# A change to a kernel

A Trainium2 kernel in raw Bass. Each change is traced through the code before it is run; then its result is given, and at the end why.

## The inputs

From the reference program:

~~~python
kernel_name = 'mk_vit_tower_cls_d1_tok_img768_r4_cedf85'
~~~

The reference program's inputs, by name, type and shape:

~~~text
x: float32 [2, 3, 64, 64]
cls_tok: float32 [1, 1, 192]
L0_tok_W0: float32 [64, 48]
L0_tok_b0: float32 [64]
L0_tok_W1: float32 [64, 192]
L0_tok_b1: float32 [64]
L0_tok_W2: float32 [64, 768]
L0_tok_b2: float32 [64]
L0_tok_Wf: float32 [192, 192]
L0_tok_bf: float32 [192]
L0_tok_idx0: int32 [4096]
L0_tok_idx1: int32 [1024]
L0_tok_idx2: int32 [256]
L0_attn_Wq: float32 [192, 192]
L0_attn_bq: float32 [192]
L0_attn_Wk: float32 [192, 192]
L0_attn_bk: float32 [192]
L0_attn_Wv: float32 [192, 192]
L0_attn_bv: float32 [192]
L0_ffn_gate_weight: float32 [8, 192]
L0_ffn_gate_bias: float32 [8]
L0_ffn_w1: float32 [8, 128, 192]
L0_ffn_w2: float32 [8, 192, 128]
L0_ffn_w3: float32 [8, 128, 192]
L0_ffn_sw1: float32 [128, 192]
L0_ffn_sw2: float32 [192, 128]
L0_ffn_sw3: float32 [128, 192]
~~~

## The kernel

This version passes the check below. Parts that the changes do not touch are left out, as marked.

~~~python
from contextlib import ExitStack
import concourse.bass as bass
from concourse import mybir
F32 = mybir.dt.float32
F32R = mybir.dt.float32r
BF16 = mybir.dt.bfloat16
I32 = mybir.dt.int32
ALU = mybir.AluOpType
ACT = mybir.ActivationFunctionType
AX = mybir.AxisListType
P = 128
B = 2
CH = 3
D = 192
D2 = D - P
NH = 12
HD = D // NH
E = 8
INTER = 128
GROUPS = 4
GP = 16
TOK = 256
CLS = TOK
N = TOK + 2
CHUNKS = TOK // P
NPIX = 4096
LOW = 16
# ... lines 28 to 30 left out
EMB = 64
TOK1, TOK2 = 64, 16
F1, F2 = 12, 48
EPS = 1e-5
SCALE = HD ** -0.5
FAR = 1e30
GATE = 2 * INTER * (E + 1)
WFF = GATE + E
RAW = WFF // 4
K_STACK = 96
PT_RING = 4
UNITS = CHUNKS * NH // 2
LAG = 4
AHEAD = 8
LOG_EXP = "natural_log_exp_and_others"
def build(nc, t, out):
    ctx = ExitStack()
    with ctx:
        def sb(name, shape, dt=F32):
            return ctx.enter_context(nc.sbuf_tensor(name, shape, dt))
        class Signals:
            def __init__(self):
                self.made = {}
            def __call__(self, name):
                if name not in self.made:
                    self.made[name] = ctx.enter_context(nc.semaphore(name))
                return self.made[name]
# ... lines 58 to 68 left out
        class Carve:
            def __init__(self):
                self.at = 0
            def __call__(self, shape, dt=F32):
# ... lines 73 to 83 left out
                return tile.rearrange(f"p ({' '.join(names)}) -> p {' '.join(names)}", **sizes) \
                    if len(names) > 1 else tile
        early, late = Carve(), Carve()
        pix = early([P, 2, ROWS0])
        pix_rest = early([P, 2, 2, ROWS0])
# ... lines 89 to 106 left out
        ident = sb("ident", [P, P])
        hres = sb("hres", [P, B, 3, D])
        logvar = sb("logvar", [P, 3])
        stats = sb("stats", [P, 3, 6])
        meanvar = sb("meanvar", [P, 3, 2])
        rstd = sb("rstd", [P, 3])
        xn = sb("xn", [P, 3, D + D2])
        xt = sb("xt", [P, B, 3, N], F32R)
        w_raw = sb("w_raw", [P, 2, RAW])
# ... lines 116 to 121 left out
        bias_v = sb("bias_v", [P, D])
        qk = sb("qk", [P, B, 4, N])
        qk_part = sb("qk_part", [P, 4, 2, N], F32R)
        q_stack = sb("q_stack", [P, B, NH, N], F32R)
# ... lines 126 to 128 left out
        blockmask = sb("blockmask", [NH, D])
        q_cls = sb("q_cls", [P, 2, NH])
        k_cls = sb("k_cls", [P, 2, NH])
        v_cls = sb("v_cls", [NH, D])
        v_block = sb("v_block", [K_STACK, NH, 32])
        negmax = sb("negmax", [P, B, CHUNKS, NH])
        nm_part = qk_part[0:NH, :, :, 0:TOK].rearrange("p (b a) k n -> p b a k n", b=B)[:, :, 0, :, :]
        nm_row = late([NH, B, TOK])
        cls_neg = sb("cls_neg", [NH, B])
        cls_sum = sb("cls_sum", [NH, B])
        cls_rsum = sb("cls_rsum", [NH, B])
        cls_probs = late([NH, B, TOK + 1])
        clskey_in = late([NH, TOK])
        clskey_probs = late([K_STACK, B, TOK])
        cls_probs_t = sb("cls_probs_t", [P, CHUNKS * NH])
        cls_sumv = late([NH, 2, D])
        ones = sb("ones", [NH, P])
        attn_t = late([P, 3, TOK])
        rsum = sb("rsum", [P, CHUNKS, NH])
        attn = late([P, CHUNKS, D])
        gexp = sb("gexp", [P, 3, E])
        gden = sb("gden", [P, 3, E])
# ... lines 151 to 156 left out
        gmsk = sb("gmsk", [P, 3, E])
        gge = late([P, 3, E * E])
        ggt = late([P, 3, E * E])
        grank = sb("grank", [P, 3, E])
        gsum = sb("gsum", [P, 3])
        cw = sb("cw", [P, B, 3, E])
        hidden_cls = sb("hidden_cls", [P, B, E])
        order = sb("order", [P, 2, GROUPS * GROUPS + E * E])
        silu = late([P, 2, N])
        out_cls = sb("out_cls", [B, D])
        bank = ctx.enter_context(nc.psum_tensor("bank", [P, 8, 512], F32))
        qk_dram = nc.dram_tensor("qk_dram", (B, 2, 2 * D, N), F32, kind="Internal").ap()
        MISC, ACC, SCORE = (7, 3), (6, 2), ((4, 5), (0, 1, 4, 5))
        MAXB = ((0, 2, 4), (0, 2))
        TURN = ((6, 7), (0, 1), (6, 7), (2, 3))
        QKB = (2, 3, 4, 5)
        VB = (6, 0)
        GATEB = (7, 3)
        FFB = ((0, 1), (4, 5))
        YB = (6, 7)
        SHAREB, YCLS = 2, 3
        QK_ROWS = (P, D2, P, D2)
        QK_AT = (0, P, D, D + P)
        PASSES = ((0, 0, 0), (1, 0, 0), (0, 0, 1), (0, 1, 2), (1, 1, 2))
        def summed(b, k, c):
            return (2 * E + 1) * b + (2 * k + c if k else 1)
        block = ctx.enter_context(nc.Block())
        @block.sync
        def _(sp):
# ... lines 186 to 195 left out
            for b in range(B):
                sp.dma_start(hres[0:1, b, 2, :], t["cls"]).then_inc(s("ld_cls"), 16)
                sp.dma_start(coarse[96:97, b, :], t["bf"]).then_inc(s("ld_fuse"), 16)
            sp.dma_start(headmask[:], t["headmask"]).then_inc(s("ld_att"), 16)
# ... lines 200 to 218 left out
            def maxima_rows(b):
                sp.wait_ge(s("v_nm"), 2 * (b + 1))
                for part in range(2):
                    sp.dma_start(q_stack[64 + part:65 + part, b, :, 0:TOK].bitcast(F32),
                                 nm_part[:, b, part, :].bitcast(F32))\
                        .then_inc(s(f"nm_in{b}"), 16)
            def store(b, c):
                sp.wait_ge(s("v_acc"), summed(b, E, c))
                sp.dma_start(out[b, 1 + c * P:1 + (c + 1) * P, :], hres[:, b, c, :]).then_inc(s("stored"), 16)
            scatter_qk(0)
            scatter_qk(1)
# ... lines 230 to 239 left out
        def _(pool):
            pool.memset(hres[:, :, 2, :], 0.0).then_inc(s("p_zero"), 1)
            pool.memset(coarse[:], 0.0).then_inc(s("p_zero"), 1)
            pool.wait_ge(s("v_gidx"), 2)
# ... lines 244 to 265 left out
            for half in range(4):
                cols = slice(half * RAW, (half + 1) * RAW)
                pool.wait_ge(s("p_split"), 2 * (half + 1))
                pool.dma_start(w_raw[:], t["w_ff"][half]).then_inc(s(f"ld_ff{half}"), 16)
                pool.wait_ge(s(f"ld_ff{half}"), 16)
                pool.tensor_copy(wf_hi[:, :, cols], w_raw[:]).then_inc(s("p_split"), 1)
                pool.wait_ge(s("p_split"), 2 * half + 3)
                pool.tensor_tensor(wf_lo[:, :, cols], w_raw[:], wf_hi[:, :, cols].bitcast(F32),
                                   ALU.subtract).then_inc(s("p_split"), 1)
        @block.scalar
        def _(act):
# ... lines 277 to 306 left out
            def inv_std(i):
                act.wait_ge(s("v_meanvar"), 3 * (i + 1))
                nc.scalar.activation(logvar[:], meanvar[:, :, 1], ACT.Ln, bias=cst[:, 3:4])\
                    .then_inc(s("a_rstd"), 1)
                act.wait_ge(s("a_rstd"), 2 * i + 1)
                nc.scalar.activation(rstd[:], logvar[:], ACT.Exp, scale=-0.5).then_inc(s("a_rstd"), 1)
            def x_high(i):
                b = i % B
                act.wait_ge(s("t_turned"), i + 1)
                if i >= B:
                    act.wait_ge(s("t_v"), b + 1)
                nc.scalar.activation(xt[:, b, 0, :], bank[:, TURN[i][0], 0:N], ACT.Copy)\
                    .then_inc(s("a_xhi"), 1)
                nc.scalar.activation(xt[:, b, 2, :], bank[:, TURN[i][1], 0:N], ACT.Copy)\
                    .then_inc(s("a_xhi"), 1)
            def qk_high(b):
                for i in range(4):
                    act.wait_ge(s("v_qk"), 4 * b + i + 1)
                    if b:
                        act.wait_ge(s("qk_out0"), 64)
                    nc.scalar.activation(qk_part[0:QK_ROWS[i], i, 0, :], qk[0:QK_ROWS[i], b, i, :], ACT.Copy)\
                        .then_inc(s("a_qkhi"), 1)
            def cls_softmax(b):
                act.wait_ge(s("v_clsmax"), b + 1)
                nc.scalar.activation(cls_probs[:, b, :], bank[0:NH, SCORE[b][0], 0:TOK + 1], ACT.Exp,
                                     bias=cls_neg[:, b:b + 1], accum_out=cls_sum[:, b:b + 1])\
                    .then_inc(s("a_cls"), 1)
            def nm_copy(b):
                act.wait_ge(s("v_nm"), 2 * (b + 1))
                nc.scalar.activation(nm_row[:, b, :], bank[0:NH, MISC[b], 0:TOK], ACT.Copy)\
                    .then_inc(s("a_nm"), 1)
            def clskey(b):
                act.wait_ge(s("v_clskey"), b + 1)
                act.wait_ge(s("p_const"), 5)
                nc.scalar.activation(clskey_probs[0:NH, b, :], clskey_in[:], ACT.Exp).then_inc(s("a_clskey"), 1)
            def exps(b, h):
                n = NH * b + h
                act.wait_ge(s("t_scores"), n + 1)
                if n >= PT_RING:
                    act.wait_ge(s("t_pv"), n - PT_RING + 1)
                nc.scalar.activation(probs[:, h % PT_RING, :, :].rearrange("p k n -> p (k n)"),
                                     bank[:, SCORE[b][h % len(SCORE[b])], :], ACT.Exp).then_inc(s("a_exp"), 1)
            def gate_exp(b):
                act.wait_ge(s("t_gate"), b + 1)
                act.wait_ge(s("p_const"), 4)
                if b:
                    act.wait_ge(s("v_gate"), 1)
                nc.scalar.activation(gexp[:, 0:2, :].rearrange("p c e -> p (c e)"),
                                     bank[:, GATEB[b], 0:2 * E], ACT.Exp, scale=-1.0)\
                    .then_inc(s("a_gate"), 1)
                nc.scalar.activation(gexp[0:2, 2, :], bank[0:2, GATEB[b], 2 * E:3 * E], ACT.Exp, scale=-1.0)\
                    .then_inc(s("a_gate"), 1)
            def silus(b, k):
                n = (E + 1) * b + k
                act.wait_ge(s("t_up"), 2 * n + 1)
                if n >= 2:
                    act.wait_ge(s("v_gate_up"), n - 1)
                nc.scalar.activation(silu[:, n % 2, :], bank[:, FFB[n % 2][0], 0:N], ACT.Silu)\
                    .then_inc(s("a_silu"), 1)
            inv_std(0)
            inv_std(1)
            x_high(0)
            x_high(1)
            qk_high(0)
            qk_high(1)
            cls_softmax(0)
            nm_copy(0)
            clskey(0)
            for h in range(NH):
                exps(0, h)
            nm_copy(1)
            cls_softmax(1)
            clskey(1)
            for h in range(NH):
                exps(1, h)
                if h == 1:
                    inv_std(2)
                if h == 4:
                    x_high(2)
                if h == 8:
                    gate_exp(0)
            for k in range(E + 1):
                silus(0, k)
                if k == 1:
                    nc.scalar.preload_act_table_set(LOG_EXP)
                    inv_std(3)
                if k == 3:
                    x_high(3)
                if k == 5:
# ... lines 396 to 399 left out
        def _(pe):
            def project(dst, w, x, weights_move):
                for n, (part, half, xpart) in enumerate(PASSES):
                    lhs, rhs = (x(xpart), w(part, half)) if weights_move else (w(part, half), x(xpart))
                    ins = pe.matmul(dst, lhs, rhs, start=(n == 0), stop=(n == len(PASSES) - 1))
                return ins
            def pick(c):
                pe.wait_ge(s("v_onehot"), 2 * c + 2)
                if c == 0:
                    pe.wait_ge(s("v_pix"), 5)
                if c >= 2:
                    pe.wait_ge(s("v_picked"), c - 1)
                for n in range(6):
                    ins = pe.matmul(bank[0:ROWS0, c % 2, :], pix_part[:, n // 2, n % 2, :],
                                    onehot[:, c % 2, n % 2, :], start=(n == 0), stop=(n == 5))
                ins.then_inc(s("t_picked"), 1)
            def embed0(c):
                pe.wait_ge(s("v_picked"), c + 1)
                if c == 0:
                    pe.wait_ge(s("ld_l0"), 16)
                for n in range(2):
                    g = 2 * c + n
                    ins = pe.matmul(bank[:, 2, 0:TOK], w_l0[:, g, :],
                                    picked[0:ROWS0, c % 3, n * TOK:(n + 1) * TOK],
                                    start=(g == 0), stop=(g == GP - 1))
                ins.then_inc(s("t_emb0"), 1)
            def turn_gathered():
                pe.wait_ge(s("ld_ident"), 16)
                pe.wait_ge(s("a_split"), 2)
                for n in range(2 * B):
                    ins = pe.transpose(bank[0:96, 3, n * P:(n + 1) * P], got_by_batch[:, n // B, n % B, :],
                                       ident[:])
                ins.then_inc(s("t_got"), 1)
            def embed12():
                pe.wait_ge(s("a_got"), 1)
                pe.wait_ge(s("ld_l12"), 64)
                for n in range(2):
                    pe.matmul(bank[0:EMB, 4, 0:P], w_l1[:, n, :], got_t[:, 0:2, n * TOK1:(n + 1) * TOK1],
                              start=(n == 0), stop=(n == 1))
                for n in range(8):
                    ins = pe.matmul(bank[0:EMB, 4, P:P + B * TOK2], w_l2[:, n, :],
                                    got_t[:, 2:4, n * TOK2:(n + 1) * TOK2], start=(n == 0), stop=(n == 7))
                ins.then_inc(s("t_emb12"), 1)
            def fuse_coarse():
                pe.wait_ge(s("a_emb12"), 2)
                for b in range(B):
                    pe.matmul(bank[0:TOK1, 5, b * D:(b + 1) * D], emb1[:, b * TOK1:(b + 1) * TOK1],
                              w_fuse12[:, 0, :], start=True, stop=True)
                    ins = pe.matmul(bank[64:64 + TOK2, 5, b * D:(b + 1) * D],
                                    emb2[:, b * TOK2:(b + 1) * TOK2], w_fuse12[:, 1, :],
                                    start=True, stop=True)
                ins.then_inc(s("t_coarse"), 1)
            def fuse(b):
                if b == 0:
                    pe.wait_ge(s("a_emb0"), 1)
                    pe.wait_ge(s("a_coarse"), 1)
                    pe.wait_ge(s("ld_fuse"), 64)
                for c in range(CHUNKS):
                    dst = bank[:, 4 + b, c * D:(c + 1) * D]
                    pe.matmul(dst, emb0[:, c * P:(c + 1) * P], w_fuse0[:, b, :], start=True, stop=False)
                    ins = pe.matmul(dst, interp[:, c * P:(c + 1) * P], coarse[:, b, :],
                                    start=False, stop=True)
                ins.then_inc(s("t_h"), 1)
            def turn(i):
                pe.wait_ge(s("v_xn"), 6 * (i + 1))
                for c in range(3):
                    rows = P if c < 2 else 2
                    cols = slice(c * P, c * P + rows)
                    pe.transpose(bank[:, TURN[i][0], cols], xn[0:rows, c, 0:P], ident[0:rows, 0:rows])
                    ins = pe.transpose(bank[:, TURN[i][1], cols], xn[0:rows, c, P:], ident[0:rows, 0:rows])
                ins.then_inc(s("t_turned"), 1)
            def w_att(cols):
                return lambda part, half: (wq_lo if part else wq_hi)[:, half, cols]
            def w_ffn(cols):
                return lambda part, half: (wf_lo if part else wf_hi)[:, half, cols]
            def x_of(b, cols):
                return lambda part: xt[:, b, part, cols]
            def proj_qk(b):
                pe.wait_ge(s("a_xhi"), 2 * (b + 1))
                pe.wait_ge(s("v_xlo"), 2 * (b + 1))
                pe.wait_ge(s("p_split"), 2)
                for i in range(4):
                    if b:
                        pe.wait_ge(s("v_qk"), i + 1)
                    cols = slice(QK_AT[i], QK_AT[i] + QK_ROWS[i])
                    project(bank[0:QK_ROWS[i], QKB[i], 0:N], w_att(cols), x_of(b, slice(0, N)), False)\
                        .then_inc(s("t_qk"), 1)
            def proj_v(b):
                cols = slice(2 * D, 3 * D)
                for c in range(CHUNKS):
                    ins = project(bank[:, VB[b], c * D:(c + 1) * D], w_att(cols),
                                  x_of(b, slice(c * P, (c + 1) * P)), True)
                ins.then_inc(s("t_v"), 1)
                if b == 0:
                    pe.wait_ge(s("v_xlo"), 4)
                    project(bank[0:NH, 7, 0:D], w_att(cols),
                            lambda part: xt[:, 0, part, CLS:CLS + 1].to_broadcast([P, NH]), True)\
                        .then_inc(s("t_vcls"), 1)
            def cls_scores(b):
                pe.wait_ge(s("v_qk"), 4 * (b + 1))
                pe.wait_ge(s("v_clsblk"), 4)
                pe.wait_ge(s("v_zero"), 4)
                if b == 0:
                    pe.wait_ge(s("v_v"), 2)
                if b:
                    pe.wait_ge(s("v_max"), UNITS * B)
                for half in range(2):
                    pe.matmul(bank[0:NH, SCORE[b][0], 0:N], q_cls[:, half, :], qk[:, b, 2 + half, :],
                              start=(half == 0), stop=(half == 1))
                for half in range(2):
                    ins = pe.matmul(bank[0:NH, ACC[b], 0:TOK], k_cls[:, half, :], qk[:, b, half, 0:TOK],
                                    start=(half == 0), stop=(half == 1))
                ins.then_inc(s("t_clsscores"), 1)
            def scores_for_max(b, u):
                n = UNITS * b + u
                c, pair = divmod(u, NH // 2)
                if u == 0:
                    pe.wait_ge(s(f"stack_in{b}"), 128)
                    pe.wait_ge(s("p_stack"), 4)
                if n == 0:
                    pe.wait_ge(s("v_v"), 4)
                    pe.wait_ge(s("v_qk"), 8)
                if n == 2:
                    pe.wait_ge(s("a_cls"), 1)
                if b or n >= 3:
                    pe.wait_ge(s("v_max"), n - (1 if b else 2))
                for j in range(2):
                    h = 2 * pair + j
                    ins = pe.matmul(bank[:, MAXB[b][u % len(MAXB[b])] + j, 0:N], q_stack[0:K_STACK, b, h, c * P:(c + 1) * P],
                                    k_stack[0:K_STACK, b, h, :], start=True, stop=True)
                ins.then_inc(s("t_formax"), 1)
            def turn_maxima(b):
                pe.wait_ge(s("v_max"), UNITS * (b + 1))
                if b == 0:
                    pe.wait_ge(s("v_vcls"), 1)
                for c in range(CHUNKS):
                    ins = pe.transpose(bank[0:NH, MISC[b], c * P:(c + 1) * P], negmax[:, b, c, :], ident[:])
                ins.then_inc(s("t_nm"), 1)
            def scores(b, h):
                n = NH * b + h
                if h == 0:
                    pe.wait_ge(s(f"nm_in{b}"), 32)
                    pe.wait_ge(s("a_cls"), b + 1)
                    if b:
                        pe.wait_ge(s("a_exp"), NH)
                if h >= len(SCORE[b]):
                    pe.wait_ge(s("a_exp"), n - len(SCORE[b]) + 1)
                for c in range(CHUNKS):
                    ins = pe.matmul(bank[:, SCORE[b][h % len(SCORE[b])], c * TOK:(c + 1) * TOK],
                                    k_stack[0:K_STACK, b, h, c * P:(c + 1) * P],
                                    q_stack[0:K_STACK, b, h, 0:TOK], start=True, stop=True)
                ins.then_inc(s("t_scores"), 1)
            def weigh(b, h):
                n = NH * b + h
                g, j = divmod(h, 4)
                if j == 0:
                    pe.wait_ge(s("a_clskey"), b + 1)
                    if b == 0 and g == 0:
                        pe.wait_ge(s("v_vcls"), 3)
                    if g:
                        pe.wait_ge(s("v_attn_t"), 3 * b + g)
                    pe.matmul(bank[:, ACC[b], 0:TOK],
                              v_block[:, 4 * g:4 * g + 4, :].rearrange("p j m -> p (j m)"),
                              clskey_probs[:, b, :], start=True, stop=False, skip_group_check=True)
                pe.wait_ge(s("a_exp"), n + 1)
                for c in range(CHUNKS):
                    ins = pe.matmul(bank[32 * j:32 * j + HD + 1, ACC[b], 0:TOK], vals[:, b, c, h, :],
                                    probs[:, h % PT_RING, c, :], start=False, stop=(c == CHUNKS - 1),
                                    skip_group_check=True)
                ins.then_inc(s("t_pv"), 1)
            def cls_turn(b):
                pe.wait_ge(s("a_nm"), b + 1)
                pe.wait_ge(s("a_cls"), b + 1)
                for c in range(CHUNKS):
                    ins = pe.transpose(bank[:, MISC[b], c * NH:(c + 1) * NH], cls_probs[:, b, c * P:(c + 1) * P],
                                       ident[0:NH, 0:NH])
                ins.then_inc(s("t_clsprobs"), 1)
            def cls_weigh(b):
                pe.wait_ge(s("v_clsprobs"), b + 1)
                for c in range(CHUNKS):
                    ins = pe.matmul(bank[0:NH, MISC[b], 0:D], cls_probs_t[:, c * NH:(c + 1) * NH],
                                    vals[:, b, c, :, 0:HD], start=(c == 0), stop=(c == CHUNKS - 1))
                ins.then_inc(s("t_clssum"), 1)
            def cls_row(b):
                pe.wait_ge(s("v_clssum"), 2 * (b + 1))
                pe.wait_ge(s("p_const"), 3)
                pe.matmul(bank[0:1, MISC[b], 0:D], ones[:, 0:1], cls_sumv[:, 1, :], start=True, stop=True)\
                    .then_inc(s("t_clsrow"), 1)
            def turn_attn(b):
                pe.wait_ge(s("v_attn_t"), 3 * (b + 1))
                pe.wait_ge(s("v_clsrow"), b + 1)
                for c, into in enumerate((MISC[b], ACC[b])):
                    for g in range(3):
                        ins = pe.transpose(bank[:, into, g * P:(g + 1) * P], attn_t[:, g, c * P:(c + 1) * P],
                                           ident[:])
                    ins.then_inc(s("t_attn"), 1)
            def gate(b):
                pe.wait_ge(s("a_xhi"), 2 * (B + b + 1))
                pe.wait_ge(s("v_xlo"), 2 * (B + b + 1))
                pe.wait_ge(s("p_split"), 10)
                cols = slice(GATE, GATE + E)
                for c in range(3):
                    rows = P if c < 2 else 2
                    ins = project(bank[0:rows, GATEB[b], c * E:(c + 1) * E], w_ffn(cols),
                                  x_of(b, slice(c * P, c * P + rows)), True)
                ins.then_inc(s("t_gate"), 1)
            def cls_shares(b):
                pe.wait_ge(s("v_gate"), b + 1)
                pe.wait_ge(s("v_xlo"), 2 * B * B)
                pe.matmul(bank[:, SHAREB, b * E:(b + 1) * E], ones[0:1, :], cw[0:1, b, 2, :],
                          start=True, stop=True).then_inc(s("t_share"), 1)
            def up(b, k):
                n = (E + 1) * b + k
                if n == 0:
                    pe.wait_ge(s("a_exp"), B * NH)
                if n >= 2:
                    pe.wait_ge(s("v_gate_up"), n - 1)
                if k == 0:
                    pe.wait_ge(s("v_xlo"), 2 * (B + b + 1))
                for j in range(2):
                    cols = slice((2 * k + j) * INTER, (2 * k + j + 1) * INTER)
                    project(bank[:, FFB[n % 2][j], 0:N], w_ffn(cols), x_of(b, slice(0, N)), False)\
                        .then_inc(s("t_up"), 1)
# ... lines 623 to 635 left out
            def down_cls():
                pe.wait_ge(s("a_gate"), 2 * B)
                pe.wait_ge(s("v_hcls"), B)
                for r in range(B):
                    pe.matmul(bank[0:B, YCLS, 0:D], cst[0:1, 4 + B * r:4 + B * (r + 1)], hres[0:1, r, 2, :],
                              start=(r == 0), stop=False)
                for k in range(E + 1):
                    ins = pe.matmul(bank[0:B, YCLS, 0:D], hidden_cls[:, :, k - 1] if k else hidden[:, :, 0, CLS],
                                    w_down[:, k, :], start=False, stop=(k == E))
                ins.then_inc(s("t_downcls"), 1)
# ... lines 646 to 656 left out
            fuse(0)
            fuse(1)
            turn(0)
            turn(1)
            proj_qk(0)
            proj_v(0)
            proj_qk(1)
            proj_v(1)
            cls_scores(0)
            for u in range(UNITS):
                scores_for_max(0, u)
            scores_for_max(1, 0)
            turn_maxima(0)
            for u in range(1, AHEAD):
                scores_for_max(1, u)
            for h in range(NH + 2):
                if h < NH:
                    scores(0, h)
                if h >= 2:
                    weigh(0, h - 2)
                if h + AHEAD < UNITS:
                    scores_for_max(1, h + AHEAD)
                if h == 3:
                    cls_turn(0)
                if h == 6:
                    cls_weigh(0)
                if h == 8:
                    turn_maxima(1)
                if h == 9:
                    cls_row(0)
                    cls_scores(1)
            turn_attn(0)
            for h in range(NH + 2):
                if h < NH:
                    scores(1, h)
                if h >= 2:
                    weigh(1, h - 2)
                if h == 3:
                    cls_turn(1)
                if h == 5:
                    turn(2)
                if h == 7:
                    cls_weigh(1)
                if h == 8:
                    gate(0)
                if h == 10:
                    cls_row(1)
            for n in range(B * (E + 1)):
                up(*divmod(n, E + 1))
                if n == 0:
                    turn_attn(1)
                if n == 3:
                    turn(3)
                if n == 6:
                    gate(1)
# ... lines 712 to 721 left out
        def _(dve):
            v = nc.vector
            for n in range(4):
                v.memset(qk[D2:P, n // 2, 2 * (n % 2) + 1, :], 0.0).then_inc(s("v_zero"), 1)
            dve.wait_ge(s("ld_gidx"), 16)
            for cols, last in ((slice(0, 8), TOK1 * GP - 1), (slice(8, 10), TOK2 * GP - 1)):
# ... lines 728 to 731 left out
            dve.wait_ge(s("v_pix"), 1)
            v.tensor_tensor(pix_rest[:, 0], pix[:], pix_part[:, 0], ALU.subtract).then_inc(s("v_pix"), 1)
            dve.wait_ge(s("v_pix"), 2)
            v.tensor_copy(pix_part[:, 1], pix_rest[:, 0]).then_inc(s("v_pix"), 1)
            dve.wait_ge(s("v_pix"), 3)
            v.tensor_tensor(pix_rest[:, 1], pix_rest[:, 0], pix_part[:, 1], ALU.subtract)\
                .then_inc(s("v_pix"), 1)
            dve.wait_ge(s("v_pix"), 4)
            v.tensor_copy(pix_part[:, 2], pix_rest[:, 1]).then_inc(s("v_pix"), 1)
            def one_hot(c):
# ... lines 742 to 754 left out
                if c >= 2:
                    dve.wait_ge(s("t_picked"), c - 1)
                for half in range(2):
                    v.tensor_scalar(onehot[:, c % 2, half, :], hi_idx[:, c % 2, :], cst[:, half:half + 1],
                                    None, ALU.is_equal).then_inc(s("v_onehot"), 1)
            def choose(c):
                dve.wait_ge(s("t_picked"), c + 1)
                dve.wait_ge(s("v_parts"), 2 * c + 2)
                if c >= 3:
                    dve.wait_ge(s("t_emb0"), c - 2)
                v.scalar_tensor_tensor(out=picked[0:ROWS0, c % 3, :], in0=lo_idx[0:ROWS0, c % 2, :],
                                       scalar=cst[0:ROWS0, 2:3], in1=bank[0:ROWS0, c % 2, :],
                                       op0=ALU.is_equal, op1=ALU.mult).then_inc(s("v_picked"), 1)
            for c in range(STEPS0):
                one_hot(c)
# ... lines 770 to 772 left out
            def take_h(b):
                dve.wait_ge(s("t_h"), b + 1)
                v.tensor_copy(hres[:, b, 0:2, :].rearrange("p c d -> p (c d)"), bank[:, 4 + b, 0:2 * D])\
                    .then_inc(s("v_h"), 1)
            def mean_var(i):
                b = i % B
                if i < B:
                    dve.wait_ge(s("v_h"), b + 1)
                    dve.wait_ge(s("ld_cls"), 32)
                else:
                    dve.wait_ge(s("v_hattn"), 2 * (b + 1))
                    dve.wait_ge(s("v_clsrow"), b + 1)
                if i:
                    dve.wait_ge(s("v_xn"), 6 * i)
                for c in range(3):
                    v.bn_stats(stats[:, c, :], hres[:, b, c, :]).then_inc(s("v_stats"), 1)
                for c in range(3):
                    dve.wait_ge(s("v_stats"), 3 * i + c + 1)
                    v.bn_aggr(meanvar[:, c, :], stats[:, c, :]).then_inc(s("v_meanvar"), 1)
            def normalise(i):
                b = i % B
                dve.wait_ge(s("a_rstd"), 2 * (i + 1))
                if i:
                    dve.wait_ge(s("t_turned"), i)
                for c in range(3):
                    v.tensor_scalar(xn[:, c, 0:P], hres[:, b, c, 0:P], meanvar[:, c, 0:1], rstd[:, c:c + 1],
                                    ALU.subtract, ALU.mult).then_inc(s("v_xn"), 1)
                    v.tensor_scalar(xn[:, c, P:].rearrange("p (t f) -> p t f", t=2),
                                    hres[:, b, c, P:].unsqueeze(1).to_broadcast([P, 2, D2]),
                                    meanvar[:, c, 0:1], rstd[:, c:c + 1],
                                    ALU.subtract, ALU.mult).then_inc(s("v_xn"), 1)
            def x_low(i):
                b = i % B
                dve.wait_ge(s("a_xhi"), 2 * (i + 1))
                v.tensor_tensor(xt[:, b, 1, :], bank[:, TURN[i][0], 0:N], xt[:, b, 0, :].bitcast(F32),
                                ALU.subtract).then_inc(s("v_xlo"), 1)
                v.tensor_tensor(xt[D2:P, b, 2, :], bank[D2:P, TURN[i][1], 0:N],
                                xt[D2:P, b, 2, :].bitcast(F32), ALU.subtract).then_inc(s("v_xlo"), 1)
            def take_qk(b):
                if b == 0:
                    dve.wait_ge(s("ld_att"), 64)
                for i in range(4):
                    rows = QK_ROWS[i]
                    if i >= 2:
                        qk_low(b, i - 2)
                    dve.wait_ge(s("t_qk"), 4 * b + i + 1)
                    v.tensor_scalar(qk[0:rows, b, i, :], bank[0:rows, QKB[i], 0:N], bias_qk[0:rows, i:i + 1],
                                    SCALE if i < 2 else 1.0, ALU.add, ALU.mult).then_inc(s("v_qk"), 1)
            def qk_low(b, i):
                rows = QK_ROWS[i]
                dve.wait_ge(s("a_qkhi"), 4 * b + i + 1)
                v.tensor_tensor(qk_part[0:rows, i, 1, :], qk[0:rows, b, i, :],
                                qk_part[0:rows, i, 0, :].bitcast(F32), ALU.subtract)\
                    .then_inc(s("v_qklo"), 1)
            def take_v(b):
                dve.wait_ge(s("t_v"), b + 1)
                dve.wait_ge(s("p_const"), 1)
                for c in range(CHUNKS):
                    v.tensor_tensor(vals[:, b, c, :, 0:HD],
                                    bank[:, VB[b], c * D:(c + 1) * D].rearrange("p (h d) -> p h d", h=NH),
                                    bias_v[:].rearrange("p (h d) -> p h d", h=NH), ALU.add)\
                        .then_inc(s("v_v"), 1)
            def cls_blocks():
                dve.wait_ge(s("v_qk"), 4)
                dve.wait_ge(s("v_zero"), 4)
                for dst, first in ((q_cls, 0), (k_cls, 2)):
                    for half in range(2):
                        v.tensor_scalar(dst[:, half, :], headmask[:, half, :],
                                        qk[:, 0, first + half, CLS:CLS + 1], None, ALU.mult)\
                            .then_inc(s("v_clsblk"), 1)
                dve.wait_ge(s("t_vcls"), 1)
                v.tensor_tensor(v_cls[:], bank[0:NH, 7, 0:D], bias_v[0:NH, :], ALU.add)\
                    .then_inc(s("v_vcls"), 1)
                dve.wait_ge(s("v_vcls"), 1)
                dve.wait_ge(s("p_const"), 2)
                v.tensor_tensor(v_block[0:NH, :, 0:HD], v_cls[:].rearrange("p (h d) -> p h d", h=NH),
                                blockmask[:].rearrange("p (h d) -> p h d", h=NH), ALU.mult)\
                    .then_inc(s("v_vcls"), 1)
                dve.wait_ge(s("ld_ident"), 16)
                v.tensor_copy(v_block[0:NH, :, HD], ident[0:NH, 0:NH]).then_inc(s("v_vcls"), 1)
            def cls_max(b):
                dve.wait_ge(s("t_clsscores"), b + 1)
                v.tensor_reduce(cls_neg[:, b:b + 1], bank[0:NH, SCORE[b][0], 0:TOK + 1], AX.X, ALU.max,
                                negate=True).then_inc(s("v_clsmax"), 1)
            def maxima(b, u):
                n = UNITS * b + u
                c, pair = divmod(u, NH // 2)
                dve.wait_ge(s("t_formax"), n + 1)
                two = MAXB[b][u % len(MAXB[b])]
                v.tensor_reduce(negmax[:, b, c, 2 * pair:2 * pair + 2], bank[:, two:two + 2, 0:TOK + 1],
                                AX.X, ALU.max, negate=True).then_inc(s("v_max"), 1)
            def nm_parts(b):
                dve.wait_ge(s("t_nm"), b + 1)
                dve.wait_ge(s("qk_out1"), 64)
                src = bank[0:NH, MISC[b], 0:TOK]
                v.tensor_copy(nm_part[:, b, 0, :], src).then_inc(s("v_nm"), 1)
                dve.wait_ge(s("v_nm"), 2 * b + 1)
                v.tensor_tensor(nm_part[:, b, 1, :], src, nm_part[:, b, 0, :].bitcast(F32), ALU.subtract)\
                    .then_inc(s("v_nm"), 1)
            def clskey_arg(b):
                dve.wait_ge(s("a_nm"), b + 1)
                dve.wait_ge(s("t_clsscores"), b + 1)
                if b:
                    dve.wait_ge(s("a_clskey"), b)
                v.tensor_tensor(clskey_in[:], bank[0:NH, ACC[b], 0:TOK], nm_row[:, b, :], ALU.add)\
                    .then_inc(s("v_clskey"), 1)
            def take_attn(b, g):
                dve.wait_ge(s("t_pv"), NH * b + 4 * (g + 1))
                if b:
                    dve.wait_ge(s("t_attn"), 2 * b)
                v.tensor_copy(attn_t[:, g, :], bank[:, ACC[b], 0:TOK]).then_inc(s("v_attn_t"), 1)
            def cls_probs_copy(b):
                dve.wait_ge(s("t_clsprobs"), b + 1)
                v.tensor_copy(cls_probs_t[:], bank[:, MISC[b], 0:CHUNKS * NH]).then_inc(s("v_clsprobs"), 1)
                v.reciprocal(cls_rsum[:, b:b + 1], cls_sum[:, b:b + 1]).then_inc(s("v_clsrsum"), 1)
            def cls_sums(b):
                dve.wait_ge(s("t_clssum"), b + 1)
                v.scalar_tensor_tensor(out=cls_sumv[:, 0, :], in0=v_cls[:], scalar=cls_probs[:, b, CLS:CLS + 1],
                                       in1=bank[0:NH, MISC[b], 0:D], op0=ALU.mult, op1=ALU.add)\
                    .then_inc(s("v_clssum"), 1)
                dve.wait_ge(s("v_clssum"), 2 * b + 1)
                dve.wait_ge(s("v_clsrsum"), b + 1)
                v.scalar_tensor_tensor(out=cls_sumv[:, 1, :], in0=cls_sumv[:, 0, :], scalar=cls_rsum[:, b:b + 1],
                                       in1=blockmask[:], op0=ALU.mult, op1=ALU.mult)\
                    .then_inc(s("v_clssum"), 1)
            def cls_add(b):
                dve.wait_ge(s("t_clsrow"), b + 1)
                row = hres[0:1, b, 2, :]
                v.tensor_tensor(row, bank[0:1, MISC[b], 0:D], row, ALU.add).then_inc(s("v_clsrow"), 1)
            def add_attn(b):
                for c, into in enumerate((MISC[b], ACC[b])):
                    n = 2 * b + c
                    dve.wait_ge(s("t_attn"), n + 1)
                    src = bank[:, into, 0:3 * P].rearrange("p (h m) -> p h m", h=NH)
                    v.reciprocal(rsum[:, c, :], src[:, :, HD]).then_inc(s("v_rsum"), 1)
                    dve.wait_ge(s("v_rsum"), n + 1)
                    v.tensor_tensor(attn[:, c, :].rearrange("p (h d) -> p h d", h=NH), src[:, :, 0:HD],
                                    rsum[:, c, :].unsqueeze(2).to_broadcast([P, NH, HD]), ALU.mult)\
                        .then_inc(s("v_attn"), 1)
                for c in range(CHUNKS):
                    dve.wait_ge(s("v_attn"), 2 * b + c + 1)
                    v.tensor_tensor(hres[:, b, c, :], hres[:, b, c, :], attn[:, c, :], ALU.add)\
                        .then_inc(s("v_hattn"), 1)
            chain = [0]
            def link(ins):
                chain[0] += 1
                ins.then_inc(s("v_chain"), 1)
                dve.wait_ge(s("v_chain"), chain[0])
            def beaten_by(vals_, n, at):
                ge = gge[:, :, 0:n * n].rearrange("p c (i j) -> p c i j", i=n)
                gt = ggt[:, :, 0:n * n].rearrange("p c (i j) -> p c i j", i=n)
                other = vals_.unsqueeze(2).to_broadcast([P, 3, n, n])
                own = vals_.unsqueeze(3).to_broadcast([P, 3, n, n])
                lower, upper = (order[:, k, at:at + n * n].unsqueeze(1).to_broadcast([P, 3, n * n])
# ... lines 927 to 936 left out
            def route_scores(b):
                dve.wait_ge(s("a_gate"), 2 * (b + 1))
                dve.wait_ge(s("ld_gate"), 32)
                link(v.tensor_scalar(gden[:], gexp[:], 1.0, None, ALU.add))
                link(v.reciprocal(gsc[:], gden[:]))
                link(v.tensor_tensor(gsb[:], gsc[:], gbias[:], ALU.add))
                link(v.tensor_tensor(ggrp[:], by_group[:, :, :, 0], by_group[:, :, :, 1], ALU.add))
            def route_groups(b):
                beaten_by(ggrp[:], GROUPS, 0)
                link(v.tensor_scalar(gsel[:], grank[:, :, 0:GROUPS], 2.0, None, ALU.is_lt))
                link(v.tensor_scalar(gpen[:], gsel[:], -1.0, FAR, ALU.add, ALU.mult))
                link(v.tensor_tensor(masked, by_group, gsel[:].unsqueeze(3).to_broadcast(wide), ALU.mult))
                link(v.tensor_tensor(masked, masked, gpen[:].unsqueeze(3).to_broadcast(wide), ALU.add))
            def route_experts(b):
                beaten_by(gmsk[:], E, GROUPS * GROUPS)
                link(v.tensor_scalar(gmsk[:], grank[:], 2.0, None, ALU.is_lt))
                link(v.tensor_tensor(gmsk[:], gmsk[:], gsc[:], ALU.mult))
                link(v.tensor_reduce(gsum[:], gmsk[:], AX.X, ALU.add))
                link(v.tensor_scalar(gsum[:], gsum[:], 1e-6, None, ALU.add))
                link(v.reciprocal(gsum[:], gsum[:]))
                v.tensor_tensor(cw[:, b, :, :], gmsk[:], gsum[:].unsqueeze(2).to_broadcast([P, 3, E]), ALU.mult)\
                    .then_inc(s("v_gate"), 1)
            def gate_up(b, k):
                n = (E + 1) * b + k
                dve.wait_ge(s("a_silu"), n + 1)
                dve.wait_ge(s("t_up"), 2 * n + 2)
                v.tensor_tensor(hidden[:, b, k, :], bank[:, FFB[n % 2][1], 0:N], silu[:, n % 2, :], ALU.mult)\
                    .then_inc(s("v_gate_up"), 1)
            def add_down(b, k):
                dve.wait_ge(s("t_down"), (E + 1) * b + k + 1)
                y = bank[:, YB[((E + 1) * b + k) % 2], 0:CHUNKS * D]
                if k == 0:
                    res = hres[:, b, 0:2, :].rearrange("p c d -> p (c d)")
                    v.tensor_tensor(res, y, res, ALU.add).then_inc(s("v_acc"), 1)
                    return
                dve.wait_ge(s("v_gate"), b + 1)
                for c in range(CHUNKS):
                    dve.wait_ge(s("v_acc"), summed(b, k - 1, c))
                    v.scalar_tensor_tensor(out=hres[:, b, c, :], in0=y[:, c * D:(c + 1) * D],
                                           scalar=cw[:, b, c, k - 1:k], in1=hres[:, b, c, :],
                                           op0=ALU.mult, op1=ALU.add).then_inc(s("v_acc"), 1)
            def share_cls(b):
                dve.wait_ge(s("t_share"), b + 1)
                dve.wait_ge(s("v_gate_up"), (E + 1) * (b + 1))
                v.tensor_tensor(hidden_cls[:, b, :], hidden[:, b, 1:, CLS], bank[:, SHAREB, b * E:(b + 1) * E],
                                ALU.mult).then_inc(s("v_hcls"), 1)
            take_h(0)
            mean_var(0)
            take_h(1)
            normalise(0)
            mean_var(1)
            normalise(1)
            x_low(0)
            x_low(1)
            take_qk(0)
            qk_low(0, 2)
            qk_low(0, 3)
            take_v(0)
            take_qk(1)
            qk_low(1, 2)
            qk_low(1, 3)
            cls_blocks()
            take_v(1)
            cls_max(0)
            for u in range(UNITS):
                maxima(0, u)
            nm_parts(0)
            clskey_arg(0)
            for u in range(UNITS):
                maxima(1, u)
            take_attn(0, 0)
            cls_probs_copy(0)
            nm_parts(1)
            cls_sums(0)
            take_attn(0, 1)
            cls_add(0)
            cls_max(1)
            clskey_arg(1)
            take_attn(0, 2)
            add_attn(0)
            mean_var(2)
            take_attn(1, 0)
            normalise(2)
            cls_probs_copy(1)
            x_low(2)
            take_attn(1, 1)
            cls_sums(1)
# ... lines 1024 to 1060 left out
def kernel(**x):
# ... lines 1062 to 1067 left out
    def rows_twice(w):
        return np.stack([w[:P], np.concatenate([w[P:], w[P:]])])
    def pad_rows(w):
        return np.concatenate([w, np.zeros((P - w.shape[0],) + w.shape[1:], w.dtype)])
    img = a["x"]
    def patches(p):
        h = img.shape[2] // p
        q = img.reshape(B, CH, h, p, h, p).transpose(2, 4, 0, 3, 5, 1)
        return q.reshape(h * h, B * p * p * CH)
# ... lines 1077 to 1119 left out
    t["gbias"] = np.tile(a["L0_ffn_gate_bias"], 3)
# ... lines 1121 to 1134 left out
    aps = {k: nc.dram_tensor(f"in_{k}", v.shape, _mybir.dt.from_np(v.dtype), kind="ExternalInput").ap()
           for k, v in t.items()}
    shape = (B, 1 + TOK, D)
    out = nc.dram_tensor("out_tokens", shape, _mybir.dt.float32, kind="ExternalOutput").ap()
# ... lines 1139 to 1141 left out
~~~

## The check

Each version is built for the chip and then run in the instruction-level simulator with its race detector on. The run must end, and the outputs must be finite and agree with the reference within bounds. A version can fail by a data race, a semaphore race, a deadlock, NaN or inf, wrong values, a read of memory that it has not written, or a refusal by the build. The simulator fills memory that was never written with NaN and refuses most reads of bytes that still belong to an earlier tile.

## Change 1, to the kernel above

~~~diff
--- before.py
+++ after.py
@@ -41,7 +41,7 @@
 PT_RING = 4
 UNITS = CHUNKS * NH // 2
 LAG = 4
-AHEAD = 8
+AHEAD = 6
 LOG_EXP = "natural_log_exp_and_others"
 def build(nc, t, out):
     ctx = ExitStack()
@@ -138,6 +138,7 @@
         cls_sum = sb("cls_sum", [NH, B])
         cls_rsum = sb("cls_rsum", [NH, B])
         cls_probs = late([NH, B, TOK + 1])
+        clskey_raw = late([NH, B, TOK])
         clskey_in = late([NH, TOK])
         clskey_probs = late([K_STACK, B, TOK])
         cls_probs_t = sb("cls_probs_t", [P, CHUNKS * NH])
@@ -166,6 +167,7 @@
         out_cls = sb("out_cls", [B, D])
         bank = ctx.enter_context(nc.psum_tensor("bank", [P, 8, 512], F32))
         qk_dram = nc.dram_tensor("qk_dram", (B, 2, 2 * D, N), F32, kind="Internal").ap()
+        CLSB = ((4, 6), (5, 7))
         MISC, ACC, SCORE = (7, 3), (6, 2), ((4, 5), (0, 1, 4, 5))
         MAXB = ((0, 2, 4), (0, 2))
         TURN = ((6, 7), (0, 1), (6, 7), (2, 3))
@@ -328,7 +330,7 @@
                         .then_inc(s("a_qkhi"), 1)
             def cls_softmax(b):
                 act.wait_ge(s("v_clsmax"), b + 1)
-                nc.scalar.activation(cls_probs[:, b, :], bank[0:NH, SCORE[b][0], 0:TOK + 1], ACT.Exp,
+                nc.scalar.activation(cls_probs[:, b, :], bank[0:NH, CLSB[b][0], 0:TOK + 1], ACT.Exp,
                                      bias=cls_neg[:, b:b + 1], accum_out=cls_sum[:, b:b + 1])\
                     .then_inc(s("a_cls"), 1)
             def nm_copy(b):
@@ -370,20 +372,20 @@
             qk_high(0)
             qk_high(1)
             cls_softmax(0)
+            cls_softmax(1)
             nm_copy(0)
             clskey(0)
             for h in range(NH):
                 exps(0, h)
             nm_copy(1)
-            cls_softmax(1)
             clskey(1)
             for h in range(NH):
                 exps(1, h)
-                if h == 1:
+                if h == 3:
                     inv_std(2)
-                if h == 4:
+                if h == 6:
                     x_high(2)
-                if h == 8:
+                if h == 9:
                     gate_exp(0)
             for k in range(E + 1):
                 silus(0, k)
@@ -461,7 +463,7 @@
                                     start=False, stop=True)
                 ins.then_inc(s("t_h"), 1)
             def turn(i):
-                pe.wait_ge(s("v_xn"), 6 * (i + 1))
+                pe.wait_ge(s("v_xn"), 4 * (i + 1))
                 for c in range(3):
                     rows = P if c < 2 else 2
                     cols = slice(c * P, c * P + rows)
@@ -499,15 +501,13 @@
                 pe.wait_ge(s("v_qk"), 4 * (b + 1))
                 pe.wait_ge(s("v_clsblk"), 4)
                 pe.wait_ge(s("v_zero"), 4)
-                if b == 0:
-                    pe.wait_ge(s("v_v"), 2)
-                if b:
-                    pe.wait_ge(s("v_max"), UNITS * B)
+                pe.wait_ge(s("v_v"), 2)
+                pe.wait_ge(s("v_vcls"), 1)
                 for half in range(2):
-                    pe.matmul(bank[0:NH, SCORE[b][0], 0:N], q_cls[:, half, :], qk[:, b, 2 + half, :],
+                    pe.matmul(bank[0:NH, CLSB[b][0], 0:N], q_cls[:, half, :], qk[:, b, 2 + half, :],
                               start=(half == 0), stop=(half == 1))
                 for half in range(2):
-                    ins = pe.matmul(bank[0:NH, ACC[b], 0:TOK], k_cls[:, half, :], qk[:, b, half, 0:TOK],
+                    ins = pe.matmul(bank[0:NH, CLSB[b][1], 0:TOK], k_cls[:, half, :], qk[:, b, half, 0:TOK],
                                     start=(half == 0), stop=(half == 1))
                 ins.then_inc(s("t_clsscores"), 1)
             def scores_for_max(b, u):
@@ -520,7 +520,7 @@
                     pe.wait_ge(s("v_v"), 4)
                     pe.wait_ge(s("v_qk"), 8)
                 if n == 2:
-                    pe.wait_ge(s("a_cls"), 1)
+                    pe.wait_ge(s("a_cls"), B)
                 if b or n >= 3:
                     pe.wait_ge(s("v_max"), n - (1 if b else 2))
                 for j in range(2):
@@ -530,8 +530,7 @@
                 ins.then_inc(s("t_formax"), 1)
             def turn_maxima(b):
                 pe.wait_ge(s("v_max"), UNITS * (b + 1))
-                if b == 0:
-                    pe.wait_ge(s("v_vcls"), 1)
+                pe.wait_ge(s("v_clsraw"), B)
                 for c in range(CHUNKS):
                     ins = pe.transpose(bank[0:NH, MISC[b], c * P:(c + 1) * P], negmax[:, b, c, :], ident[:])
                 ins.then_inc(s("t_nm"), 1)
@@ -539,7 +538,6 @@
                 n = NH * b + h
                 if h == 0:
                     pe.wait_ge(s(f"nm_in{b}"), 32)
-                    pe.wait_ge(s("a_cls"), b + 1)
                     if b:
                         pe.wait_ge(s("a_exp"), NH)
                 if h >= len(SCORE[b]):
@@ -663,6 +661,7 @@
             proj_qk(1)
             proj_v(1)
             cls_scores(0)
+            cls_scores(1)
             for u in range(UNITS):
                 scores_for_max(0, u)
             scores_for_max(1, 0)
@@ -674,32 +673,31 @@
                     scores(0, h)
                 if h >= 2:
                     weigh(0, h - 2)
-                if h + AHEAD < UNITS:
-                    scores_for_max(1, h + AHEAD)
-                if h == 3:
+                for u in (AHEAD + 2 * h, AHEAD + 2 * h + 1):
+                    if u < UNITS:
+                        scores_for_max(1, u)
+                if h == 4:
                     cls_turn(0)
                 if h == 6:
+                    turn_maxima(1)
                     cls_weigh(0)
-                if h == 8:
-                    turn_maxima(1)
-                if h == 9:
+                if h == 10:
                     cls_row(0)
-                    cls_scores(1)
             turn_attn(0)
             for h in range(NH + 2):
                 if h < NH:
                     scores(1, h)
                 if h >= 2:
                     weigh(1, h - 2)
-                if h == 3:
+                if h == 4:
                     cls_turn(1)
-                if h == 5:
+                if h == 6:
                     turn(2)
                 if h == 7:
                     cls_weigh(1)
-                if h == 8:
+                if h == 9:
                     gate(0)
-                if h == 10:
+                if h == 12:
                     cls_row(1)
             for n in range(B * (E + 1)):
                 up(*divmod(n, E + 1))
@@ -783,7 +781,7 @@
                     dve.wait_ge(s("v_hattn"), 2 * (b + 1))
                     dve.wait_ge(s("v_clsrow"), b + 1)
                 if i:
-                    dve.wait_ge(s("v_xn"), 6 * i)
+                    dve.wait_ge(s("v_xn"), 4 * i)
                 for c in range(3):
                     v.bn_stats(stats[:, c, :], hres[:, b, c, :]).then_inc(s("v_stats"), 1)
                 for c in range(3):
@@ -795,12 +793,10 @@
                 if i:
                     dve.wait_ge(s("t_turned"), i)
                 for c in range(3):
-                    v.tensor_scalar(xn[:, c, 0:P], hres[:, b, c, 0:P], meanvar[:, c, 0:1], rstd[:, c:c + 1],
+                    v.tensor_scalar(xn[:, c, 0:D], hres[:, b, c, :], meanvar[:, c, 0:1], rstd[:, c:c + 1],
                                     ALU.subtract, ALU.mult).then_inc(s("v_xn"), 1)
-                    v.tensor_scalar(xn[:, c, P:].rearrange("p (t f) -> p t f", t=2),
-                                    hres[:, b, c, P:].unsqueeze(1).to_broadcast([P, 2, D2]),
-                                    meanvar[:, c, 0:1], rstd[:, c:c + 1],
-                                    ALU.subtract, ALU.mult).then_inc(s("v_xn"), 1)
+                dve.wait_ge(s("v_xn"), 4 * i + 3)
+                v.tensor_copy(xn[:, :, D:], xn[:, :, P:D]).then_inc(s("v_xn"), 1)
             def x_low(i):
                 b = i % B
                 dve.wait_ge(s("a_xhi"), 2 * (i + 1))
@@ -813,7 +809,7 @@
                     dve.wait_ge(s("ld_att"), 64)
                 for i in range(4):
                     rows = QK_ROWS[i]
-                    if i >= 2:
+                    if b == 0 and i >= 2:
                         qk_low(b, i - 2)
                     dve.wait_ge(s("t_qk"), 4 * b + i + 1)
                     v.tensor_scalar(qk[0:rows, b, i, :], bank[0:rows, QKB[i], 0:N], bias_qk[0:rows, i:i + 1],
@@ -852,8 +848,9 @@
                 v.tensor_copy(v_block[0:NH, :, HD], ident[0:NH, 0:NH]).then_inc(s("v_vcls"), 1)
             def cls_max(b):
                 dve.wait_ge(s("t_clsscores"), b + 1)
-                v.tensor_reduce(cls_neg[:, b:b + 1], bank[0:NH, SCORE[b][0], 0:TOK + 1], AX.X, ALU.max,
+                v.tensor_reduce(cls_neg[:, b:b + 1], bank[0:NH, CLSB[b][0], 0:TOK + 1], AX.X, ALU.max,
                                 negate=True).then_inc(s("v_clsmax"), 1)
+                v.tensor_copy(clskey_raw[:, b, :], bank[0:NH, CLSB[b][1], 0:TOK]).then_inc(s("v_clsraw"), 1)
             def maxima(b, u):
                 n = UNITS * b + u
                 c, pair = divmod(u, NH // 2)
@@ -871,10 +868,10 @@
                     .then_inc(s("v_nm"), 1)
             def clskey_arg(b):
                 dve.wait_ge(s("a_nm"), b + 1)
-                dve.wait_ge(s("t_clsscores"), b + 1)
+                dve.wait_ge(s("v_clsraw"), b + 1)
                 if b:
                     dve.wait_ge(s("a_clskey"), b)
-                v.tensor_tensor(clskey_in[:], bank[0:NH, ACC[b], 0:TOK], nm_row[:, b, :], ALU.add)\
+                v.tensor_tensor(clskey_in[:], clskey_raw[:, b, :], nm_row[:, b, :], ALU.add)\
                     .then_inc(s("v_clskey"), 1)
             def take_attn(b, g):
                 dve.wait_ge(s("t_pv"), NH * b + 4 * (g + 1))
@@ -992,26 +989,28 @@
             qk_low(0, 2)
             qk_low(0, 3)
             take_v(0)
+            cls_blocks()
             take_qk(1)
-            qk_low(1, 2)
-            qk_low(1, 3)
-            cls_blocks()
             take_v(1)
+            for i in range(4):
+                qk_low(1, i)
             cls_max(0)
+            cls_max(1)
             for u in range(UNITS):
                 maxima(0, u)
             nm_parts(0)
+            maxima(1, 0)
+            maxima(1, 1)
             clskey_arg(0)
-            for u in range(UNITS):
+            for u in range(2, UNITS):
                 maxima(1, u)
             take_attn(0, 0)
             cls_probs_copy(0)
             nm_parts(1)
             cls_sums(0)
             take_attn(0, 1)
+            clskey_arg(1)
             cls_add(0)
-            cls_max(1)
-            clskey_arg(1)
             take_attn(0, 2)
             add_attn(0)
             mean_var(2)
~~~

### Trace

1. The diff in order.
 - `AHEAD` goes 8 to 6, and a late-carved `clskey_raw` and `CLSB = ((4, 6), (5, 7))` are added.
 - `cls_softmax` reads bank `CLSB[b][0]`. In the ACT queue `cls_softmax(1)` moves up, and `inv_std(2)`, `x_high(2)`, `gate_exp(0)` move to h = 3, 6, 9.
 - `turn` and `mean_var` count `v_xn` by 4. `normalise` writes three slices and one copy.
 - `cls_scores` writes `CLSB` banks and loses `v_max`; its waits are now `v_v` 2 and `v_vcls` 1 for both b.
 - `scores_for_max` n == 2 waits `a_cls` 2; `turn_maxima` waits `v_clsraw` 2; `scores` drops `a_cls`.
 - PE order: `cls_scores(1)` follows `cls_scores(0)`, and the loop positions move.
 - `take_qk(1)` no longer calls `qk_low`. `cls_max` also copies to `clskey_raw`, which `clskey_arg` reads.
 - DVE order: `cls_blocks()` moves ahead of `take_qk(1)`, and `qk_low(1, i)`, `cls_max(1)`, `maxima`, `clskey_arg` are rearranged.

2. `v_xn` counts. `normalise(i)` gives three increments per chunk loop and one for the copy, so 4 per call. For i = 0 the inner wait is 3 and `turn(0)` waits 4; for i = 2 they are 11 and 12. `mean_var(i)` waits 4i, the end of the previous call. The slice `D:` of the 256-wide `xn` row is 64 wide, as is `P:D`, and source and destination do not overlap. The copy waits for its three producers on the same engine, which the Trainium skill's VectorE page requires (its pipeline drain does not make a read after a write safe). This closes.

3. Banks of `cls_scores(1)`. It writes 5 and 7. Bank 5 was last used by `proj_qk(1)` i = 3, read by `take_qk(1)` as `v_qk` 8; the wait is 4·2 = 8. Bank 7 was read by the `v_cls` add, `v_vcls` 1, which is waited for. Both close.

4. Banks of `cls_scores(0)`. It writes 4 and 6. Bank 6 was `VB[0]`, read by `take_v(0)`, whose two increments satisfy `v_v` 2. That bank closes.
 Bank 4 is `QKB[2]`. The PE queue runs `proj_qk(0)`, `proj_v(0)`, `proj_qk(1)`, `proj_v(1)`, `cls_scores(0)`. So the last content of bank 4 is batch 1's i = 2 projection, rows 0:128, columns 0:258, announced as `t_qk` 7. Its reader is DVE `take_qk(1)` i = 2: `bank[0:rows, QKB[i], 0:N]`, which raises `v_qk` to 7.
 Question: what makes the new write of `bank[0:NH, 4, 0:N]` follow that read?

5. The waits of `cls_scores(0)`, each against the new DVE order (`take_qk(0)`, two `qk_low`, `take_v(0)`, `cls_blocks()`, `take_qk(1)`, `take_v(1)`, ...):
 - `v_qk` 4·(0+1) = 4: met by `take_qk(0)` alone.
 - `v_clsblk` 4: the four multiplies in `cls_blocks`, now before `take_qk(1)`.
 - `v_zero` 4: the memsets at the start.
 - `v_v` 2: `take_v(0)`.
 - `v_vcls` 1: also in `cls_blocks`, which needs only `t_vcls` from `proj_v(0)`.
 None needs an instruction of `take_qk(1)`. In the earlier order `cls_blocks` followed `take_qk(1)`, so `v_clsblk` 4 came from instructions queued behind the bank-4 read in DVE's strict FIFO; that protection left with the move.

6. Could an earlier PE wait supply the order? `proj_qk(1)` waits `v_qk` i+1, at most 4 at i = 3, which concerns batch 0's reads. It also waits `a_xhi` 4, `v_xlo` 4 and `p_split` 2, all upstream of `take_qk(1)`. `proj_v(1)` contains no wait, since its inner wait is under `b == 0`. So PE can reach the bank-4 write with `v_qk` at 4, while DVE has yet to read the batch 1 values at i = 2. In the other direction, `take_qk(1)` waits `t_qk` 7 only, not anything from `cls_scores`.
 The write and the read overlap on partitions 0 to 11 of bank 4, columns 0 to 257, with no order. The Trainium skill's PSUM page says a TensorE write and a VectorE read on one bank and quadrant at once collide, and the hardware does not arbitrate. If the write lands first, batch 1's key rows 0 to 11 are replaced. The suspicion ends in a data race.

7. `clskey_raw` writer and readers. `cls_max(b)` writes row b with one `v_clsraw` increment, and `clskey_arg(b)` waits b+1. Bank 6 is next written by `weigh(0, 0)`, after `turn_maxima(0)`'s `v_clsraw` 2; bank 7 by `turn_maxima(0)` itself, under the same wait. The operand is SBUF and the other input `nm_row` is SBUF, with both starting at partition 0. Closed. `Carve.__call__` is partly left out, so its placement is not judged.

8. Bank 4 and 5 reuse by the maxima: at n = 2, `MAXB[0][2]` is 4 and covers 4 and 5. `a_cls` 2 means both softmaxes ended, and each follows its `v_clsmax`. Before it, n = 0 and 1 use banks 0 to 3, with `v_v` 4 and `v_qk` 8 waited at n = 0. No deadlock: ACT runs both softmaxes before `nm_copy(0)`, and DVE both `cls_max` before `maxima`.

9. Later loop order. With `AHEAD` 6, units 1 to 5 come before the loop, then h = 0 gives 6, 7, h = 1 gives 8, 9, h = 2 gives 10, 11; all 12 once. `turn_maxima(1)` at h = 6 needs `v_max` 24, and DVE reaches those before `take_attn(0, 0)`, needing only `clskey_arg(0)`, fed by `nm_copy(0)`. `clskey_arg(1)` needs `nm_copy(1)`, after `exps(0, 11)`. That needs `scores(0, 11)` and `t_pv` 8; the PE steps to h = 11 need `v_attn_t` 2 and `v_clssum` 2, both produced earlier by DVE. No cycle.
 In batch 1, `inv_std(2)` after `exps(1, 3)` needs `mean_var(2)`, which precedes `take_attn(1, 0)`; that last needs `t_pv` 16, reachable from `exps(1, 3)`. `turn(2)` at h = 6 needs `v_xn` 12 from `normalise(2)`, and `x_high(2)` follows `exps(1, 6)`, whose scores are issued earlier in h = 6. No cycle found.

10. Weighing. One fault stands: the bank-4 write of `cls_scores(0)` is unordered with the bank-4 read of `take_qk(1)` i = 2. It lies early in the run, ahead of the `scores_for_max`, `scores` and `weigh` loops, and no printed wait closes it on any schedule. Wrong values may follow from it, but the unordered pair is met first. The forecast is a data race on PSUM bank 4.

Verdict before the run: it fails with a data race (chance of passing: 4 in 100).

### Result

The version failed with a data race.

~~~text
PsumBankConflict: PSUM bank conflict (core 0): DVE READ(bank) and the earlier PE WRITE(bank) both use PSUM bank 4, partitions 0-31, and nothing orders them: the earlier instruction is PE instruction #169 and engine DVE is only synchronized with PE instructions through #152.
Prior Instruction I-647 :  PE Matmult out=[dt.float32@bank_set+2048:[[4096, 12], [1, 258]]] in=[dt.float32@qk_set+774:[[2064, 128], [1, 258]], dt.float32@q_cls_set+12:[[24, 128], [1, 12]]] start_tensor_calc=False stop_tensor_calc=True tile_size=(128, 32) tile_position=(0, 0) 
Current Instruction I-1473 : DVE TensorScalarPtr wait:S[t_qk]>=7 out=[dt.float32@qk_set+1548:[[2064, 128], [1, 258]]] in=[dt.float32@bank_set+2048:[[4096, 128], [1, 258]], dt.float32@bias_qk_set+2:[[4, 128], [1, 1]], 1] op0=AluOpType.add reverse0=False op1=AluOpType.mult reverse1=False apply_transpose=False is_tensor_scalar_addr=False is_scalar_tensor_tensor=False is_tensor_tensor_scan=False negate_second_output=False  update:S[v_qk]++1
~~~

## Trying a fix

Steps 4 to 6 found this fault. The PE write is `cls_scores(0)`, 12 partitions by 258 columns of bank 4; the DVE read waiting `t_qk` 7 is `take_qk(1)` at i = 2. The write must wait for `v_qk` 7; 8 is what `cls_scores(1)` already needs next.

~~~diff
--- before.py
+++ after.py
@@ -499,5 +499,5 @@
                         .then_inc(s("t_vcls"), 1)
             def cls_scores(b):
-                pe.wait_ge(s("v_qk"), 4 * (b + 1))
+                pe.wait_ge(s("v_qk"), 4 * B)
                 pe.wait_ge(s("v_clsblk"), 4)
                 pe.wait_ge(s("v_zero"), 4)
~~~

A count of 8 places both calls after all batch 1 reads of the projection banks. No cycle forms: `take_qk(1)` needs only `proj_qk(1)`, which precedes `cls_scores(0)` in the PE queue. The later banks and loop positions recount cleanly. What remains is the placement of the late `clskey_raw`, whose carving is left out, and any left-out wait that the new order of `qk_low` or the `v_xn` count affects. Chance of passing: 85 in 100.

The patched version passed the check.

The run confirms that no unordered pair or deadlock is left in the simulator; the patched version was not run on a chip. The patch cures the fault. A count of 7 would order bank 4, so 8 gives up the overlap of `cls_scores(0)` with the i = 3 read. "The write must wait for `v_qk` 7" is too strong: running `cls_blocks()` after `take_qk(1)` again also orders it. "needs only `proj_qk(1)`" is false: `cls_blocks()` stands ahead in the DVE queue and waits for `t_vcls`, raised by the earlier `proj_v(0)`. "all batch 1 reads of the projection banks" is too wide: `v_qk` 8 covers the reads of banks 2 to 5, but not the read of bank 0 in `take_v(1)`, a bank that `cls_scores` does not write.

## Why change 1 failed

The deciding rule is from the Trainium skill's PSUM page: a TensorE write and a VectorE read must not meet in one bank and quadrant. The kernel before the change also wrote bank 4 here, as `SCORE[0][0]`, but DVE ran `cls_blocks()` after `take_qk(1)`, so `v_clsblk` 4 implied the read. A chip is exposed too: an overlap raises `PSUM_COLLISION`, and a write landing first replaces batch 1's key rows 0 to 11.

The trace in hindsight. Step 5 decided it, by showing that no wait of `cls_scores(0)` needs `take_qk(1)` once `cls_blocks()` moves; steps 4 and 6 name the message's pair.

Step 5 is false in "which needs only `t_vcls` from `proj_v(0)`": `cls_blocks()` also waits for `v_qk` 4, `v_zero` 4, `p_const` 2 and `ld_ident` 16. None of these needs `take_qk(1)`, so the finding holds.

Step 9 is false in "needing only `clskey_arg(0)`": before `v_max` 24 DVE must also pass `nm_parts(0)`, waiting `t_nm` 1 and `qk_out1` 64, and needs `t_formax` 24. PE issues `turn_maxima(0)` before the loop and the last units at h = 2, so no cycle follows.

The patched version's pass supports the closings in steps 2, 3, 7, 8 and 9 in the simulator. Step 7 left `Carve` placement unjudged.

To carry over. When instructions move earlier in an engine's queue, list each wait elsewhere that counts their increments. Check which reads and writes, in PSUM or SBUF, were formerly queued before them and now stand behind them, so that the wait no longer covers them.
